# A change to a kernel

A Trainium2 kernel in Tile for eight cores. Each change is traced through the code before it is run; then its result is given, and at the end why.

## The inputs

From the reference program:

~~~python
kernel_name = 'mk_adaln_ffn_d2_seqx_r8_6ee376'
~~~

The reference program's inputs, by name, type and shape, before any split over the cores:

~~~text
x: bfloat16 [32, 128, 128]
fside_BxS_0: bfloat16 [32, 128]
cond_1024: bfloat16 [32, 128]
L0_cond_coeffs: bfloat16 [3, 3, 3]
L0_ffn_Wg: bfloat16 [128, 8]
L0_ffn_bg: bfloat16 [8]
L0_ffn_W1: bfloat16 [8, 128, 256]
L0_ffn_b1: bfloat16 [8, 256]
L0_ffn_W2: bfloat16 [8, 256, 128]
L0_ffn_b2: bfloat16 [8, 128]
L1_cond_Wx: bfloat16 [128, 128]
L1_cond_Wh: bfloat16 [128, 128]
L1_cond_b: bfloat16 [128]
L1_ffn_ln_scale: bfloat16 [128]
L1_ffn_ln_bias: bfloat16 [128]
L1_ffn_gate_w: bfloat16 [8, 128]
L1_ffn_Wg: bfloat16 [8, 128, 256]
L1_ffn_Wu: bfloat16 [8, 128, 256]
L1_ffn_Wd: bfloat16 [8, 256, 128]
L1_ffn_sWg: bfloat16 [128, 256]
L1_ffn_sWu: bfloat16 [128, 256]
L1_ffn_sWd: bfloat16 [256, 128]
~~~

## The kernel

This version passes the check below. Parts that the changes do not touch are left out, as marked.

~~~python
# ... lines 1 to 6 stand in the diff
AF = mybir.ActivationFunctionType
OP = mybir.AluOpType
AX = mybir.AxisListType
E = 8
D = 128
NB = 32
# ... lines 13 to 19 stand in the diff
        "x": (b, None, None),
        "fside_BxS_0": (b, None),
        "cond_1024": (b, None),
    }
def _bc(ap, n):
    return ap.unsqueeze(len(ap.shape)).to_broadcast(list(ap.shape) + [n])
def _top2_gates(nc, pool, pre, lg, inv_t, eps, gt, w):
    v = nc.vector
    t3 = lambda n: pool.tile([128, 2, E], F32, name=pre + n)
    t2 = lambda n: pool.tile([128, 2], F32, name=pre + n)
    z, s2, rd = t2("z"), t2("s2"), t2("rd")
    mx, d, th, sel, den, ex, es = (t3(n) for n in "mx d th sel den ex es".split())
    for r in range(2):
        v.max(out=mx[:, r, :], in_=lg[:, r, :])
    yield
    w.tensor_tensor(d[:], lg, _bc(mx[:, :, 0], E), OP.subtract)
    yield
    v.tensor_tensor(sel[:], lg, _bc(mx[:, :, 1], E), OP.is_ge)
    yield
    nc.scalar.activation(th[:], d[:], AF.Tanh, scale=0.5 * inv_t)
    yield
    v.tensor_scalar(den[:], th[:], -1.0, 1.0, OP.mult, OP.add)
    yield
    v.reciprocal(den[:], den[:])
    w.tensor_scalar(ex[:], th[:], 1.0, None, OP.add)
    yield
    w.tensor_tensor(ex[:], ex[:], den[:], OP.mult)
    yield
    w.tensor_tensor(es[:], ex[:], sel[:], OP.mult)
    yield
    v.tensor_reduce(z[:], ex[:], AX.X, OP.add)
    v.tensor_reduce(s2[:], es[:], AX.X, OP.add)
    yield
    v.scalar_tensor_tensor(rd[:], z[:], float(eps), s2[:], OP.mult, OP.add)
    yield
    v.reciprocal(rd[:], rd[:])
    yield
    w.tensor_tensor(gt, es[:], _bc(rd[:], E), OP.mult)
    yield
def kernel(tc, ins, outs):
    nc = tc.nc
    out = outs[0]
    v, s, pe, g = nc.vector, nc.scalar, nc.tensor, nc.gpsimd
    const_np = np.zeros((128, 152), ml_dtypes.bfloat16)
    const_np[:, :128] = np.eye(128)
    mask_np = np.zeros((128, 12), np.float32)
    for n in range(4):
        for a in range(3):
            for b in range(3):
                r = n * 9 + a * 3 + b
                mask_np[r, 0:4] = (a >= 1, a == 0, a == 2, a != 2)
                mask_np[r, 4:8] = (b >= 1, b == 0, b == 2, b != 2)
                mask_np[r, 8 + n] = 1
    const_np[:, 128:152] = mask_np.view(ml_dtypes.bfloat16)
    const_d = nc.inline_tensor(const_np, "constbf")
    with tc.sbuf_pool(name="const", bufs=1) as cp, tc.sbuf_pool(name="work", bufs=1) as wp, \
            tc.sbuf_pool(name="rot", bufs=3) as rp, tc.psum_pool(name="ps", bufs=1) as pp:
        def bank(i, shape=(128, 512), dt=F32, name="bk"):
            return pp.tile(list(shape), dt, name=name, tag=f"k{i}", bufs=1)
        s.preload_act_table(AF.Gelu)
# ... lines 80 to 82 left out
        CT = cp.tile([128, 152], BF, name="CT")
        nc.scalar.dma_start(out=CT[:], in_=const_d[:])
        nc.sync.dma_start(out=FC[0][:], in_=f[:, :].unsqueeze(1).to_broadcast([4, 9, 128]))
        I = CT[:, 0:128]
# ... lines 87 to 91 left out
        X = [cp.tile([128, 2, D], BF, name=f"X{h}") for h in range(2)]
        xv_ = [ins["x"][2 * h:2 * h + 2, :, :].flatten().rearrange("(p r d) -> p r d", p=128, r=2) for h in range(2)]
        Wx = cp.tile([128, 128], BF, name="Wx")
        Wh = cp.tile([128, 128], BF, name="Wh")
        nc.scalar.dma_start(out=X[0][:], in_=xv_[0])
# ... lines 97 to 101 left out
        bgp = cp.tile([128, 2, E], BF, name="bgp")
        v.memset(bgp[:], 0.0)
        nc.gpsimd.dma_start(out=bpad[0:1, :], in_=ins["L1_cond_b"][:].unsqueeze(0))
        nc.gpsimd.dma_start(out=X[1][:], in_=xv_[1])
        W1 = cp.tile([128, E, 256], BF, name="W1")
        W2 = cp.tile([128, E, 2, D], BF, name="W2")
        w1v = ins["L0_ffn_W1"][:, :, :].rearrange("e d h -> d e h")
        w2v = ins["L0_ffn_W2"][:, :, :].rearrange("e (p c) d -> p e c d", c=2)
        b1r = cp.tile([8, 256], BF, name="b1r")
        b2r = cp.tile([8, D], BF, name="b2r")
        nc.sync.dma_start(out=Wh[:], in_=ins["L1_cond_Wh"][:, :])
        nc.sync.dma_start(out=W1[:, 0:4, :], in_=w1v[:, 0:4, :])
        nc.sync.dma_start(out=b1r[:], in_=ins["L0_ffn_b1"][:, :])
        nc.sync.dma_start(out=W2[:, 0:4], in_=w2v[:, 0:4])
        nc.sync.dma_start(out=W1[:, 4:8, :], in_=w1v[:, 4:8, :])
        nc.sync.dma_start(out=W2[:, 4:8], in_=w2v[:, 4:8])
        nc.sync.dma_start(out=b2r[:], in_=ins["L0_ffn_b2"][:, :])
        Wg0 = cp.tile([128, E], BF, name="Wg0")
        nc.gpsimd.dma_start(out=Wg0[:], in_=ins["L0_ffn_Wg"][:, :])
        nc.gpsimd.dma_start(out=bgp[0:1, :, :], in_=ins["L0_ffn_bg"][:].unsqueeze(0).to_broadcast([2, E]).unsqueeze(0))
        hc4 = cp.tile([4, 128], BF, name="hc4")
        nc.gpsimd.dma_start(out=hc4[:], in_=c[:, :])
        gwr = cp.tile([8, 128], BF, name="gwr")
        nc.gpsimd.dma_start(out=gwr[:], in_=ins["L1_ffn_gate_w"][:, :])
        lnr = cp.tile([2, 128], BF, name="lnr")
        nc.gpsimd.dma_start(out=lnr[0:1, :], in_=ins["L1_ffn_ln_scale"][:].unsqueeze(0))
        nc.gpsimd.dma_start(out=lnr[1:2, :], in_=ins["L1_ffn_ln_bias"][:].unsqueeze(0))
        Wg = cp.tile([128, 9, 256], BF, name="Wg")
        Wu = cp.tile([128, 9, 256], BF, name="Wu")
        Wd = cp.tile([128, 9, 2, D], BF, name="Wd")
        nc.gpsimd.dma_start(out=Wg[:, 8, :], in_=ins["L1_ffn_sWg"][:, :])
        nc.gpsimd.dma_start(out=Wu[:, 8, :], in_=ins["L1_ffn_sWu"][:, :])
        nc.gpsimd.dma_start(out=Wd[:, 8], in_=ins["L1_ffn_sWd"][:, :].rearrange("(p c) d -> p c d", c=2))
        nc.gpsimd.dma_start(out=Wg[:, 0:8, :], in_=ins["L1_ffn_Wg"][:, :, :].rearrange("e d h -> d e h"))
        nc.gpsimd.dma_start(out=Wu[:, 0:8, :], in_=ins["L1_ffn_Wu"][:, :, :].rearrange("e d h -> d e h"))
        nc.gpsimd.dma_start(out=Wd[:, 0:8], in_=ins["L1_ffn_Wd"][:, :, :].rearrange("e (p c) d -> p e c d", c=2))
        e0 = cp.tile([128, 128], BF, name="e0")
        v.memset(e0[:], 0.0)
        v.memset(e0[0:1, :], 1.0)
        ones16 = cp.tile([128, 256], BF, name="ones16")
        v.memset(ones16[:], 1.0)
        one1 = cp.tile([128, 1], F32, name="one1")
        v.memset(one1[:], 1.0 / 128)
        mh = cp.tile([128, 2], F32, name="mh")
        g.memset(mh[:], -0.5)
        m128 = cp.tile([128, 128], F32, name="m128")
        g.memset(m128[:], 1.0 / 128)
        F36 = cp.tile([36, 3, 128], BF, name="F36")
        G36 = cp.tile([36, 2, 256], BF, name="G36")
        b1T = cp.tile([128, 2, 8], F32, name="b1T")
        h0T = cp.tile([128, 4], FP16, name="h0T")
        class Half:
            pass
        a, b = Half(), Half()
        for h, z in enumerate((a, b)):
            z.h = h
            z.xT = cp.tile([128, 256], BF, name=f"xT{h}")
            z.dW = cp.tile([128, 256], BF, name=f"dW{h}")
            z.gt0 = cp.tile([128, 2, E], F32, name=f"gtA{h}")
            z.gt1 = cp.tile([128, 2, E], F32, name=f"gtB{h}")
            z.yT = cp.tile([128, 256], BF, name=f"yT{h}")
            z.xp = cp.tile([128, 256], FP16, name=f"xp{h}")
# ... lines 164 to 170 stand in the diff
            wz = bank(k, name="wz")
            for _ in range(n):
                pe.matmul(wz[:], dz[:, 0:128], dz[:], start=True, stop=True)
        def powers():
            s.activation(y1[0][:], FC[0][:], AF.Identity, scale=mk[:, 0:1], bias=mk[:, 1:2])
            s.activation(y2[0][:], FC[0][:], AF.Identity, scale=mk[:, 2:3], bias=mk[:, 3:4])
            v.tensor_scalar(y1[1][:], FC[1][:], mk[:, 4:5], mk[:, 5:6], OP.mult, OP.add)
            v.tensor_scalar(y2[1][:], FC[1][:], mk[:, 6:7], mk[:, 7:8], OP.mult, OP.add)
            gtab(0)
            gtab(1)
            for i in (2, 1, 0):
                v.scalar_tensor_tensor(F36[:, i, :], y1[0][:], cf[:, i:i + 1], y2[0][:], OP.mult, OP.mult)
        def gtab(n):
            gv = G36[:, n // 2].rearrange("p (c n q) -> p n c q", c=2, n=2)[:, n % 2]
            v.scalar_tensor_tensor(gv, y1[1][:].rearrange("p (q c) -> p c q", c=2), mk[:, 8 + n:9 + n],
                                   y2[1][:].rearrange("p (q c) -> p c q", c=2), OP.mult, OP.mult)
        def transp(z):
            wps = bank((1, 4)[z.h], (128, 256), BF, name="wps")
            for r in range(2):
                pe.transpose(wps[:, r * 128:(r + 1) * 128], X[z.h][:, r, :], I)
            s.copy(z.xT[:], wps[:])
        def cond(z):
            h = z.h
            P01 = bank(6, (128, 2, 256), name="P01")
            P2 = bank(5, (128, 256), name="P2")
            for i in (2, 1, 0):
                pe.matmul(P2[:] if i == 2 else P01[:, i, :], F36[:, i, :], G36[:, h, :], start=True, stop=True)
            yield
            ta = wp.tile([128, 256], F32, name=f"ta{h}")
            v.tensor_tensor(ta[:], z.xT[:], P2[:], OP.mult)
            yield
            v.tensor_tensor(ta[:], ta[:], P01[:, 1, :], OP.add)
            yield
            v.tensor_tensor(ta[:], ta[:], z.xT[:], OP.mult)
            yield
            v.tensor_tensor(z.dW[:], ta[:], P01[:, 0, :], OP.add)
# ... lines 207 to 213 stand in the diff
                pe.matmul(lp[:, r, :], z.dW[:, r * 128:(r + 1) * 128], Wg0[:], start=False, stop=r == 1,
                          skip_group_check=True)
            lg = wp.tile([128, 2, E], F32, name=f"lg{h}")
            v.tensor_copy(lg[:], lp[:])
            yield
            yield from _top2_gates(nc, wp, f"a{h}", lg[:], 1.0 / 5.0, 1e-9, z.gt0[:], v)
            z.gb = wp.tile([128, 2, E], BF, name=f"gb0{h}")
# ... lines 221 to 245 stand in the diff
                for cc in range(2):
                    pe.matmul(dst[:, r, :], hh[:, cc, r * 128:(r + 1) * 128], W2[:, e, cc, :],
                              start=cc == 0, stop=cc == 1)
        def prod0(z, e):
            n = 1 if e >= 6 else 2
            z.pr[e] = rp.tile([128, n, 2, D], BF, name="pr", tag="pr")
            gv_ = z.gt0[:, :, e:e + n].rearrange("p r e -> p e r")
            src = z.oe.pop(e)[:]
            v.tensor_tensor(z.pr[e][:], src.unsqueeze(1) if n == 1 else src, _bc(gv_, D), OP.mult)
        def accum0(z, e):
            if z.yp is None:
                z.yp = bank(7, (128, 256), name="yp")
            pr = z.pr.pop(e)
            for k in range(1 if e >= 6 else 2):
                for r in range(2):
# ... lines 261 to 277 stand in the diff
                    prod0(z, 6)
                    accum0(z, 2)
                yield
                gelu0(z, e, 1)
# ... lines 282 to 289 stand in the diff
                yield
        def tail0(z):
            accum0(z, 4)
            yield
# ... lines 294 to 304 stand in the diff
            yield
            xp = bank(6 if z.h == 0 else 1, (128, 256), name="xp")
            pe.matmul(xp[:], Wx[:], z.xT[:], start=True, stop=False)
            pe.matmul(xp[:], bpad[:], ones16[:], start=False, stop=False)
            pe.matmul(xp[:], Wx[:], z.yT[:], start=False, stop=True)
            v.tensor_scalar(z.xp[:], xp[:], 60000.0, -60000.0, OP.min, OP.max)
            yield
        def classes(ap):
            return ap.rearrange("p (c n q ch) -> p ch c n q", c=2, n=2, ch=2)
        def sweep_bank(z, stop, k):
            ps = bank(k, (128, 8, 2, NB), name="step")
            xv = classes(z.xT[:])
            for ch in range(2):
                pe.matmul(ps[:, 2 * ch:2 * ch + 2], Wx[:], xv[:, ch], start=ch == 0, stop=False, skip_group_check=True)
            pe.matmul(ps[:, 0:4], bpad[:], ones16[:], start=False, stop=stop, skip_group_check=True)
            return ps
        def cls(ap, k):
            return ap.rearrange("p (c n q ch) -> p c ch n q", c=2, n=2, ch=2)[:, k % 2, k // 2]
        def steps(z, ps, prev, last, end, mid=None):
            for k in range(4):
                if prev is not None:
                    pe.matmul(ps[:, k], Wh[:], prev, start=False, stop=True, skip_group_check=True)
                if last:
                    dst = cls(z.H[:], k)
                elif k == 3:
                    dst = end[:, :, 1:1 + NB]
# ... lines 331 to 411 stand in the diff
                    hi, lo = fg[:, 0, :], fg[:, 1, :]
                    sv = sa[:].rearrange("p r d -> p (r d)")
                    v.tensor_copy(hi, sv)
                    v.tensor_tensor(lo, sv, hi, OP.subtract)
# ... lines 416 to 426 stand in the diff
            gw = cp.tile([128, 8], F32, name="gw")
            v.tensor_copy(gw[:], gwp)
            ln = cp.tile([128, 2], F32, name="ln")
            v.tensor_copy(ln[:], lnp)
            gs = cp.tile([128, 8], F32, name="gs")
            v.tensor_scalar(gs[:], gw[:], ln[:, 0:1], None, OP.mult)
# ... lines 433 to 441 stand in the diff
            v.tensor_copy(Rt[:, 0:8], gc[:])
            v.tensor_tensor(Rt[:, 9:17], gc[:], Rt[:, 0:8], OP.subtract)
            v.memset(Rt[:, 8:9], 1.0 / 128)
            v.tensor_copy(cb[:], cb_p)
# ... lines 446 to 457 stand in the diff
                pe.matmul(rl[:, r, 0:8], z.H[:, cs], Rt[:, 9:17], start=False, stop=False, skip_group_check=True)
# ... lines 459 to 465 stand in the diff
            w.tensor_tensor(var[:], rs[:, :, 9], var[:], OP.subtract)
            yield
            w.tensor_scalar(var[:], var[:], 1e-5, None, OP.add)
            yield
            g.tensor_tensor(var[:], var[:], mh[:], OP.pow)
            yield
            lg = wp.tile([128, 2, E], F32, name=f"lgb{h}")
            w.tensor_tensor(lg[:], rs[:, :, 0:8], _bc(var[:], E), OP.mult)
# ... lines 474 to 584 stand in the diff
            with tc.collective(replica_groups=[list(range(8))], shared_outs=[every[:]], sems=1) as cc_:
                (recv,) = cc_.sems
                cc_.remote_dma_broadcast_einops(every[:], z.mine[:].rearrange("p r d -> p (r d)"), remote_sem=recv,
                                                repeat="R p f -> S p R f")
                cc_.wait_inc(recv, 16, acquire=[every[:]])
            ov = out[:, :, :].rearrange("(R h n) t d -> h R (n t d)", R=8, h=2)[h].rearrange("R (p f) -> p R f", p=128)
            nc.sync.dma_start(out=ov, in_=every[:])
        def step(gen, n=1):
            ok = True
            for _ in range(n):
                ok = next(gen, 0) is None
            return ok
        def drain(*gens):
            gens = list(gens)
            while gens:
                gens = [q for q in gens if step(q)]
        ET = mybir.EngineType
        with tc.manual_schedule(engines={ET.PE, ET.Activation, ET.DVE}):
            warm(8)
            powers()
            transp(a)
            ca, cb_, ga, gb = cond(a), cond(b), guess(a), guess(b)
            step(ca)
            step(ga)
            transp(b)
            step(ca)
            warm(1)
            gtab(2)
            step(ga)
            step(gb)
            step(ca)
            b1p = bank(1, (128, 2, 8), name="b1p")
            for cc in range(2):
                pe.matmul(b1p[:, cc, :], b1r[:, cc::2], I[0:8, 0:8], start=True, stop=True)
            warm(1)
            step(ga)
            step(gb)
            step(ca)
            warm(1)
            drain(ca)
            v.tensor_copy(b1T[:], b1p[:])
# ... lines 626 to 632 stand in the diff
            step(l0a, 1)
            step(gb)
            gtab(3)
            step(rt, 2)
            h0p = bank(4, (128, 4), name="h0p")
            pe.matmul(h0p[:], hc4[:], I[0:4, 0:4], start=True, stop=True)
            v.tensor_scalar(h0T[:], h0p[:], 60000.0, -60000.0, OP.min, OP.max)
            for z in (a, b):
                for i in range(2):
                    g.tensor_copy(z.ends[i][:, :, 0:1], h0T[:, 2 * z.h:2 * z.h + 2].unsqueeze(2))
            step(l0a, 1)
            step(cb_)
            step(rt, 1)
            step(cb_)
            step(l0a, 1)
            step(rt, 3)
            step(cb_)
            step(rt, 2)
            step(l0a, 1)
            step(cb_)
            drain(rt)
            drain(cb_)
            rtb = router0(b)
# ... lines 656 to 727 stand in the diff
~~~

## The check

Each version is built for the chip and then run in the instruction-level simulator with its race detector on. The run must end, and the outputs must be finite and agree with the reference within bounds. A version can fail by a data race, a semaphore race, a deadlock, NaN or inf, wrong values, a read of memory that it has not written, or a refusal by the build. The simulator fills memory that was never written with NaN and refuses most reads of bytes that still belong to an earlier tile. Tile gives a tile its slot at its first write; tiles of one tag take their slots in the order in which the code first writes them, while other ready work may be reordered; a deadlock over slots is found when the kernel is built.

## Change 1, to the kernel above

~~~diff
--- before.py
+++ after.py
@@ -1,6 +1,6 @@
 import numpy as np
 import ml_dtypes
-from concourse import mybir
+from concourse import bass, mybir
 F32 = mybir.dt.float32
 BF = mybir.dt.bfloat16
 FP16 = mybir.dt.float16
@@ -13,7 +13,7 @@
 W = 2 * NB
 SWEEPS = 5
 TOL = 2.0 ** -9
-POOL_E = (4, 5)
+POOL_I = ((), (4, 6))
 def input_shard_spec():
     b = ("core_a", "core_b", "hbm")
     return {
@@ -164,7 +164,7 @@
             z.H = cp.tile([128, 256], FP16, name=f"H{h}")
             z.ends = [cp.tile([128, 2, NB + 1], FP16, name=f"end{h}{i}") for i in range(2)]
             z.mine = cp.tile([128, 2, D], BF, name=f"mine{h}")
-            z.oes = {}
+            z.yp, z.u, z.hh, z.oe, z.pr = None, {}, {}, {}, {}
         y1 = [wp.tile([36, 128], BF, name=f"y1{i}") for i in range(2)]
         y2 = [wp.tile([36, 128], BF, name=f"y2{i}") for i in range(2)]
         def warm(n, k=0):
@@ -207,7 +207,7 @@
             yield
         def router0(z):
             h = z.h
-            lp = bank(7, (128, 2, E), name="lp")
+            lp = bank((7, 6)[z.h], (128, 2, E), name="lp")
             pe.matmul(lp[:].rearrange("p r e -> p (r e)"), e0[:], bgp[:].rearrange("p r e -> p (r e)"), start=True,
                       stop=False, skip_group_check=True)
             for r in range(2):
@@ -221,25 +221,25 @@
             v.tensor_copy(z.gb[:], z.gt0[:])
             yield
         def gates_t(z):
-            gTp = bank(5 if z.h == 0 else 2, (8, 256), name="gTp")
+            gTp = bank((5, 6)[z.h], (8, 256), name="gTp")
             for r in range(2):
                 pe.matmul(gTp[:, r * 128:(r + 1) * 128], z.gb[:, r, :], I, start=True, stop=True)
             z.gT = wp.tile([8, 256], BF, name=f"gT{z.h}")
             v.tensor_copy(z.gT[:], gTp[:])
         def up0(z, e):
             z.u[e] = bank(e % 2, (128, 2, 256), name="u")
-            z.hh[e] = rp.tile([128, 2, 256], BF, name="h0", tag="h0")
+            z.hh[e] = rp.tile([128, 2, 256], BF, name="h0", tag="h0", bufs=5)
             for cc in range(2):
                 pe.matmul(z.u[e][:, cc, :], W1[:, e, cc::2], z.dW[:], start=True, stop=True)
         def gelu0(z, e, cc):
             s.activation(z.hh[e][:, cc, :], z.u[e][:, cc, :], AF.Gelu, bias=b1T[:, cc, e:e + 1])
         def down0(z, e):
             if e >= 6:
-                z.oe[e] = bank(((3, 4), (4, 0))[z.h][e - 6], (128, 2, D), name="oe")
+                z.oe[e] = bank(((3, 4), (2, 3))[z.h][e - 6], (128, 2, D), name="oe")
                 dst = z.oe[e]
             else:
                 if e % 2 == 0:
-                    z.oe[e] = bank(((3, 4, 2), (3, 4, 3))[z.h][e // 2], (128, 2, 2, D), name="oe")
+                    z.oe[e] = bank(((3, 4, 2), (2, 3, 4))[z.h][e // 2], (128, 2, 2, D), name="oe")
                 dst = z.oe[e - e % 2][:, e % 2]
             hh = z.hh.pop(e)
             for r in range(2):
@@ -261,17 +261,16 @@
                     pe.matmul(z.yp[:, r * 128:(r + 1) * 128], pr[:, k, r, :], I, start=e + k + r == 0, stop=False,
                               skip_group_check=True)
         def experts0(z):
-            z.yp, z.u, z.hh, z.oe, z.pr = None, {}, {}, {}, {}
             up0(z, 0)
             yield
-            prods = ({3: (0,), 4: (2,), 6: (4,)}, {4: (0,), 5: (2,), 6: (4,)})[z.h]
             for e in range(E):
                 gelu0(z, e, 0)
                 if e + 1 < E:
                     up0(z, e + 1)
-                if e == (6, 7)[z.h]:
+                else:
+                    up0(b, 0)
+                if e == 6:
                     gates_t(z)
-                if e == 6:
                     accum0(z, 0)
                 if e == 7:
                     down0(z, 6)
@@ -282,8 +281,8 @@
                 z.u.pop(e)
                 if 0 < e < 7:
                     down0(z, e - 1)
-                for p in prods.get(e, ()):
-                    prod0(z, p)
+                if e in (3, 4, 6):
+                    prod0(z, {3: 0, 4: 2, 6: 4}[e])
                 if e == 7:
                     down0(z, 7)
                     prod0(z, 7)
@@ -294,11 +293,12 @@
             pe.matmul(z.yp[:], b2r[:], z.gT[:], start=False, stop=False, skip_group_check=True)
             accum0(z, 6)
             yield
+            z.ps = sweep_bank(z, False, 5 + z.h)
+            yield
             accum0(z, 7)
             yv, pv = classes(z.yT[:]), classes(z.yp[:])
             for ch in range(2):
                 v.tensor_copy(yv[:, ch], pv[:, ch])
-            z.ps = sweep_bank(z, False, 5 if z.h == 0 else 2)
             yield
             for ch in range(2):
                 pe.matmul(z.ps[:, 2 * ch:2 * ch + 2], Wx[:], yv[:, ch], start=False, stop=False, skip_group_check=True)
@@ -331,81 +331,80 @@
                 else:
                     st = rp.tile([128, 2, NB], FP16, name="st", tag=f"st{z.h}")
                     dst = st[:]
+                if k == 3 and mid:
+                    mid()
                 s.activation(dst, ps[:, k], AF.Tanh)
                 prev = dst
-                if k == 2 and mid:
-                    mid()
                 yield
         def guess(z):
             yield from steps(z, sweep_bank(z, True, 2 + z.h), None, False, z.ends[1])
-        def fill(z, k):
-            ps = bank(k, (128, 8, 2, NB), name="step")
+        def fill(z, ps):
             xv = classes(z.xp[:])
             for ch in range(2):
                 pe.matmul(ps[:, 2 * ch:2 * ch + 2], I, xv[:, ch], start=ch == 0, stop=False, skip_group_check=True)
-            return ps
         def rnn(z):
-            def mid():
-                z.nps = fill(z, (6, 5)[w % 2])
             for w in range(SWEEPS):
-                yield from steps(z, z.ps, z.ends[(w + 1) % 2][:, :, 0:NB], w == SWEEPS - 1, z.ends[w % 2],
-                                 mid if w < SWEEPS - 1 else None)
-                z.ps = z.nps
+                h0, h1 = (slice(4 * q, 4 * q + 4) for q in (w % 2, 1 - w % 2))
+                yield from steps(z, z.ps[:, h0], z.ends[(w + 1) % 2][:, :, 0:NB], w == SWEEPS - 1, z.ends[w % 2],
+                                 (lambda: fill(z, z.ps[:, h1])) if w < SWEEPS - 1 else None)
         def verify(zs):
             d = wp.tile([128, 2, 2, NB - 1], F32, name="vd")
+            cn = wp.tile([128, 2], F32, name="vc")
             for z in zs:
                 v.tensor_tensor(d[:, z.h], cls(z.H[:], 3)[:, :, 0:NB - 1], z.ends[SWEEPS % 2][:, :, 1:NB], OP.subtract)
+                v.tensor_reduce(cn[:, z.h:z.h + 1], d[:, z.h].rearrange("p n q -> p (n q)"), AX.X, OP.max,
+                                apply_absolute_value=True)
+                v.tensor_scalar(cn[:, z.h:z.h + 1], cn[:, z.h:z.h + 1], TOL, None, OP.is_le)
                 yield
-            cn = wp.tile([128, 1], F32, name="vc")
-            v.tensor_reduce(cn[:], d[:].rearrange("p h n q -> p (h n q)"), AX.X, OP.max, apply_absolute_value=True)
-            v.tensor_scalar(cn[:], cn[:], TOL, None, OP.is_le)
-            yield
-            vp = bank(7, (1, 1), name="vp")
-            pe.matmul(vp[:], cn[:], m128[:, 0:1], start=True, stop=True)
+            vp = b.rl[0:1, 20:21]
+            for z in zs:
+                pe.matmul(vp, cn[:, z.h:z.h + 1], m128[:, 0:1], start=False, stop=z.h == 1, skip_group_check=True)
             bad = wp.tile([1, 1], mybir.dt.int32, name="bad")
-            v.tensor_scalar(bad[:], vp[:], 1.0, None, OP.is_lt)
+            v.tensor_scalar(bad[:], vp, 2.0, None, OP.is_lt)
             a.flag = nc.values_load(bad[:], skip_runtime_bounds_check_because="only compared with 0")
             yield
-        def redo(zs):
+        def redo(zs, k):
+            wg, wu = (t[:].rearrange("p e (j c) -> p c e j", c=2) for t in (Wg, Wu))
+            flat = lambda ap: ap.rearrange("p a j -> p (a j)")
             with tc.If(a.flag != 0):
                 for z in zs:
                     st = z.ends[SWEEPS % 2]
                     with tc.For_i(0, NB, 1):
-                        ps = fill(z, 7)
+                        ps = bank(k, (128, 8, 2, NB), name="step")
+                        fill(z, ps)
                         prev = st[:, :, 0:NB]
-                        for k in range(4):
-                            pe.matmul(ps[:, k], Wh[:], prev, start=False, stop=True, skip_group_check=True)
-                            prev = cls(z.H[:], k)
-                            s.activation(prev, ps[:, k], AF.Tanh)
+                        for q in range(4):
+                            pe.matmul(ps[:, q], Wh[:], prev, start=False, stop=True, skip_group_check=True)
+                            prev = cls(z.H[:], q)
+                            s.activation(prev, ps[:, q], AF.Tanh)
                         v.tensor_copy(st[:, :, 1:1 + NB], prev)
-                    drain(router1(z, 7, v))
+                    fgt = wp.tile([128, 2, 9], F32, name=f"fw{z.h}")
+                    drain(router1(z, k, v, fgt[:, :, 0:E], "f"))
+                    v.memset(fgt[:, :, E:E + 1], 1.0 - z.h)
                     sa = wp.tile([128, 2, D], F32, name=f"fa{z.h}")
-                    yb = bank(7, (128, 2, D), name="fy")
+                    yb = bank(k, (128, 2, D), name="fy")
                     for r in range(2):
                         pe.matmul(yb[:, r, :], z.yT[:, r * 128:(r + 1) * 128], I, start=True, stop=True)
                     v.tensor_copy(sa[:], yb[:])
                     fg = wp.tile([128, 2, 256], BF, name=f"fg{z.h}")
                     ft = wp.tile([128, 2, 256], BF, name=f"ft{z.h}")
-                    for e in range(9 - z.h):
-                        gp = bank(7, (128, 2, 256), name="fgp")
+                    with tc.For_i(0, 9, 1) as e:
+                        gp = bank(k, (128, 2, 256), name="fgp")
                         for cc in range(2):
-                            pe.matmul(gp[:, cc, :], Wg[:, e, cc::2], z.H[:], start=True, stop=True)
+                            pe.matmul(gp[:, cc, :], flat(wg[:, cc, bass.ds(e, 1), :]), z.H[:], start=True, stop=True)
                         s.activation(fg[:], gp[:], AF.Silu)
-                        up = bank(7, (128, 2, 256), name="fup")
+                        up = bank(k, (128, 2, 256), name="fup")
                         for cc in range(2):
-                            pe.matmul(up[:, cc, :], Wu[:, e, cc::2], z.H[:], start=True, stop=True)
+                            pe.matmul(up[:, cc, :], flat(wu[:, cc, bass.ds(e, 1), :]), z.H[:], start=True, stop=True)
                         v.tensor_tensor(ft[:], fg[:], up[:], OP.mult)
-                        po = bank(7, (128, 2, D), name="fo")
+                        po = bank(k, (128, 2, D), name="fo")
                         for r in range(2):
                             for cc in range(2):
-                                pe.matmul(po[:, r, :], ft[:, cc, r * 128:(r + 1) * 128], Wd[:, e, cc, :],
-                                          start=cc == 0, stop=cc == 1)
+                                pe.matmul(po[:, r, :], ft[:, cc, r * 128:(r + 1) * 128],
+                                          flat(Wd[:, bass.ds(e, 1), cc, :]), start=cc == 0, stop=cc == 1)
                         for r in range(2):
-                            if e == 8:
-                                v.tensor_tensor(sa[:, r, :], sa[:, r, :], po[:, r, :], OP.add)
-                            else:
-                                v.scalar_tensor_tensor(sa[:, r, :], po[:, r, :], z.gt1[:, r, e:e + 1], sa[:, r, :],
-                                                       OP.mult, OP.add)
+                            v.scalar_tensor_tensor(sa[:, r, :], po[:, r, :], fgt[:, r, bass.ds(e, 1)], sa[:, r, :],
+                                                   OP.mult, OP.add)
                     if z.h == 0:
                         v.tensor_tensor(z.mine[:], sa[:], X[0][:], OP.add)
                         continue
@@ -416,11 +415,9 @@
                     accf = z.acc[:].rearrange("p r d -> p (r d)")
                     pe.matmul(accf, I, hi, start=True, stop=False, skip_group_check=True)
                     pe.matmul(accf, I, lo, start=False, stop=False, skip_group_check=True)
-                    v.memset(z.gt1[:], 0.0)
-                    for p in z.pend:
-                        v.memset(p[:], 0.0)
+                    v.memset(Wd[:, 0:E], 0.0)
         def consts1():
-            cps = bank(2, name="cps")
+            cps = bank(0, name="cps")
             gwp, lnp = cps[:, 0:8], cps[:, 8:10]
             pe.matmul(gwp, gwr[:], I[0:8, 0:8], start=True, stop=True)
             pe.matmul(lnp, lnr[:], I[0:2, 0:2], start=True, stop=True)
@@ -433,9 +430,10 @@
             lnb = cp.tile([128, 128], F32, name="lnb")
             v.tensor_copy(lnb[:], ln[:, 1:2].to_broadcast([128, 128]))
             yield
-            cps = bank(3, name="cps")
+            cps = bank(4, name="cps")
             mean_p, cb_p = cps[:, 16:24], cps[:, 24:32]
             pe.matmul(mean_p, m128[:], gs[:], start=True, stop=True)
+            yield
             pe.matmul(cb_p, lnb[:], gw[:], start=True, stop=True)
             gc = cp.tile([128, 8], F32, name="gc")
             v.tensor_tensor(gc[:], gs[:], mean_p, OP.subtract)
@@ -446,12 +444,13 @@
             yield
         Rt = cp.tile([128, 17], BF, name="Rt")
         cb = cp.tile([128, 8], F32, name="cb")
-        def router1(z, k, w):
-            h = z.h
+        def router1(z, k, w, gt, pre=""):
+            h = f"{pre}{z.h}"
             hsq = wp.tile([128, 256], F32, name=f"hsq{h}")
             v.tensor_tensor(hsq[:], z.H[:], z.H[:], OP.mult)
             yield
-            rl = bank(k, (128, 2, 10), name="rl")
+            bk = z.rl = bank(k, (128, 32), name="rl")
+            rl = bk[:, 0:20].rearrange("p (r x) -> p r x", r=2)
             for r in range(2):
                 cs = slice(r * 128, (r + 1) * 128)
                 pe.matmul(rl[:, r, 0:9], z.H[:, cs], Rt[:, 0:9], start=r == 0, stop=False, skip_group_check=True)
@@ -459,7 +458,7 @@
                 pe.matmul(rl[:, r, 9:10], hsq[:, cs], one1[:], start=False, stop=r == 1, skip_group_check=True)
             yield
             rs = wp.tile([128, 2, 10], F32, name=f"rs{h}")
-            s.copy(rs[:], rl[:])
+            s.copy(rs[:], rl)
             var = wp.tile([128, 2], F32, name=f"var{h}")
             w.tensor_tensor(var[:], rs[:, :, 8], rs[:, :, 8], OP.mult)
             yield
@@ -474,111 +473,59 @@
             yield
             w.tensor_tensor(lg[:], lg[:], cb[:].unsqueeze(1).to_broadcast([128, 2, E]), OP.add)
             yield
-            yield from _top2_gates(nc, wp, f"b{h}", lg[:], 1.0, 1e-5, z.gt1[:], g)
-        ORDERS = [[8] + list(range(8)), list(range(8)) + [8]]
-        def g1(z, i):
-            z.gp[i] = bank(((0, 2), (5, 0))[z.h][i % 2], (128, 2, 256), name="gp")
-            for cc in range(2):
-                pe.matmul(z.gp[i][:, cc, :], Wg[:, ORDERS[z.h][i], cc::2], z.H[:], start=True, stop=True)
-        def u1(z, i):
-            z.up[i] = bank((1, 3)[(i + z.h) % 2], (128, 2, 256), name="up")
-            for cc in range(2):
-                pe.matmul(z.up[i][:, cc, :], Wu[:, ORDERS[z.h][i], cc::2], z.H[:], start=True, stop=True)
-        def experts1(z, rt):
-            nxt = lambda n: [next(rt, None) for _ in range(n)]
-            oe, ts, wait, pend = None, {}, [], []
-            z.pend = pend
-            z.gp, z.up, z.acc = {}, {}, None
-            ORDER = ORDERS[z.h]
-            n = len(ORDER)
-            def acc():
-                if z.acc is None:
-                    z.acc = bank(7 if z.h == 0 else 6, (128, 2, D), name="acc")
-                    for r in range(2):
-                        pe.matmul(z.acc[:, r, :], z.yT[:, r * 128:(r + 1) * 128], I, start=r == 0, stop=False,
-                                  skip_group_check=True)
-                return z.acc
-            def accum(last=False):
-                p = pend.pop(0)
-                accf = acc()[:].rearrange("p r d -> p (r d)")
-                for k in range(2):
-                    pe.matmul(accf, I, p[:, k].rearrange("p r d -> p (r d)"), start=False, stop=last and k == 1,
+            yield from _top2_gates(nc, wp, f"b{h}", lg[:], 1.0, 1e-5, gt, w)
+        class L1:
+            def __init__(self, z):
+                self.z, h = z, z.h
+                self.order = ([8] + list(range(8)), list(range(8)) + [8])[h]
+                self.gb, self.ub = ((0, 2), (2, 0))[h], ((1, 3), (3, 1))[h]
+                self.gp, self.up, self.sg, self.t, self.oe = {}, {}, {}, {}, {}
+                z.pend, z.acc = {}, None
+            def G(self, i):
+                p = self.gp[i] = bank(self.gb[i % 2], (128, 2, 256), name="gp")
+                for cc in range(2):
+                    pe.matmul(p[:, cc, :], Wg[:, self.order[i], cc::2], self.z.H[:], start=True, stop=True)
+            def U(self, i):
+                p = self.up[i] = bank(self.ub[i % 2], (128, 2, 256), name="up")
+                for cc in range(2):
+                    pe.matmul(p[:, cc, :], Wu[:, self.order[i], cc::2], self.z.H[:], start=True, stop=True)
+            def S(self, i):
+                self.sg[i] = rp.tile([128, 2, 256], BF, name="sg", tag="sg")
+                s.activation(self.sg[i][:], self.gp.pop(i)[:], AF.Silu)
+            def T(self, i):
+                t = self.t[i] = rp.tile([128, 2, 256], BF, name="t1", tag="t1", bufs=4)
+                if i in POOL_I[self.z.h]:
+                    us = rp.tile([128, 2, 256], BF, name="us", tag="us")
+                    s.copy(us[:], self.up.pop(i)[:])
+                    g.tensor_tensor(t[:], self.sg.pop(i)[:], us[:], OP.mult)
+                else:
+                    v.tensor_tensor(t[:], self.sg.pop(i)[:], self.up.pop(i)[:], OP.mult)
+            def acc(self):
+                z = self.z
+                z.acc = bank(7 - z.h, (128, 2, D), name="acc")
+                for r in range(2):
+                    pe.matmul(z.acc[:, r, :], z.yT[:, r * 128:(r + 1) * 128], I, start=r == 0, stop=False,
                               skip_group_check=True)
-            def prods():
-                while wait:
-                    pe_, po = wait.pop(0)
-                    p = rp.tile([128, 2, 2, D], BF, name="pr1", tag="pr")
-                    gv_ = z.gt1[:, :, pe_ - 1:pe_ + 1].rearrange("p r e -> p e r")
-                    v.tensor_tensor(p[:], po[:], _bc(gv_, D), OP.mult)
-                    pend.append(p)
-            def down(j):
-                nonlocal oe
-                e, t = ORDER[j], ts.pop(j)
-                if e == 8:
-                    for r in range(2):
-                        for cc in range(2):
-                            pe.matmul(acc()[:, r, :], t[:, cc, r * 128:(r + 1) * 128], Wd[:, e, cc, :],
-                                      start=False, stop=j == n - 1 and r + cc == 2, skip_group_check=True)
-                    return
-                if e % 2 == 0:
-                    oe = bank(4 if z.h == 0 else (2, 4)[e // 2 % 2], (128, 2, 2, D), name="oe1")
+            def D(self, i):
+                e, t = self.order[i], self.t.pop(i)
+                if e < 8 and e % 2 == 0:
+                    self.oe[e // 2] = bank(4 + e // 2 % 2, (128, 2, 2, D), name="oe1")
                 for r in range(2):
                     for cc in range(2):
-                        pe.matmul(oe[:, e % 2, r, :], t[:, cc, r * 128:(r + 1) * 128], Wd[:, e, cc, :],
-                                  start=cc == 0, stop=cc == 1)
-                if e % 2 == 1:
-                    wait.append((e, oe))
-            done = 0
-            g1(z, 0)
-            yield
-            u1(z, 0)
-            if z.h:
-                acc()
-            yield
-            for i in range(n):
-                e = ORDER[i]
-                sg = rp.tile([128, 2, 256], BF, name="sg", tag="sg")
-                ts[i] = rp.tile([128, 2, 256], BF, name="t1", tag="t1", bufs=4)
-                s.activation(sg[:], z.gp.pop(i)[:], AF.Silu)
-                if i + 1 < n:
-                    g1(z, i + 1)
-                nxt(0 if z.h else 1)
-                yield
-                if e in POOL_E:
-                    us = rp.tile([128, 2, 256], BF, name="us", tag="us")
-                    s.copy(us[:], z.up.pop(i)[:])
-                    g.tensor_tensor(ts[i][:], sg[:], us[:], OP.mult)
-                else:
-                    v.tensor_tensor(ts[i][:], sg[:], z.up.pop(i)[:], OP.mult)
-                if i + 1 < n:
-                    u1(z, i + 1)
-                if pend:
-                    accum()
-                lag = 2 if z.h == 0 or (i and ORDER[i - 1] in POOL_E) else 1
-                while done <= i - lag:
-                    down(done)
-                    done += 1
-                nxt(0 if z.h else 20 if i == 4 else 1)
-                if i >= 4:
-                    prods()
-                yield
-            if ORDER[-1] == 8:
-                prods()
-                while pend:
-                    accum()
-                while done < n:
-                    down(done)
-                    done += 1
-            else:
-                while done < n:
-                    down(done)
-                    done += 1
-                prods()
-                yield
-                while pend:
-                    accum(len(pend) == 1)
-            v.tensor_tensor(z.mine[:], z.acc[:], X[z.h][:], OP.add)
-            yield
+                        dst = self.z.acc[:, r, :] if e == 8 else self.oe[e // 2][:, e % 2, r, :]
+                        pe.matmul(dst, t[:, cc, r * 128:(r + 1) * 128], Wd[:, e, cc, :], start=e < 8 and cc == 0,
+                                  stop=e < 8 and cc == 1, skip_group_check=e == 8)
+            def P(self, k):
+                p = self.z.pend[k] = rp.tile([128, 2, 2, D], BF, name="pr1", tag="pr")
+                gv_ = self.z.gt1[:, :, 2 * k:2 * k + 2].rearrange("p r e -> p e r")
+                v.tensor_tensor(p[:], self.oe.pop(k)[:], _bc(gv_, D), OP.mult)
+            def A(self, k):
+                p = self.z.pend.pop(k)
+                for q in range(2):
+                    pe.matmul(self.z.acc[:].rearrange("p r d -> p (r d)"), I, p[:, q].rearrange("p r d -> p (r d)"),
+                              start=False, stop=k == 3 and q == 1, skip_group_check=True)
+            def fin(self):
+                v.tensor_tensor(self.z.mine[:], self.z.acc[:], X[self.z.h][:], OP.add)
         def ship(z):
             h = z.h
             every = cp.tile([128, 8, 256], BF, name=f"every{h}")
@@ -626,7 +573,7 @@
             step(ga)
             step(gb)
             warm(1)
-            l0a, l0b = experts0(a), experts0(b)
+            l0a = experts0(a)
             rt = router0(a)
             step(l0a, 1)
             step(rt, 1)
@@ -656,72 +603,140 @@
             cs = consts1()
             while 7 not in a.u:
                 step(l0a)
-            step(l0a)
-            step(l0b, 1)
-            drain(l0a)
+                step(rtb, 2)
+            drain(rtb)
+            step(l0a, 3)
+            gates_t(b)
             ta, tb = tail0(a), tail0(b)
             ra, rb = rnn(a), rnn(b)
+            def gl(e):
+                gelu0(b, e, 0)
+                gelu0(b, e, 1)
+                b.u.pop(e)
+            up0(b, 1)
+            gl(0)
             step(ta)
-            step(l0b, 1)
-            step(ta, 2)
-            step(l0b, 1)
+            up0(b, 2)
+            step(ta)
+            gl(1)
+            step(ta)
+            step(ta)
+            up0(b, 3)
+            down0(b, 0)
+            gl(2)
+            down0(b, 1)
+            gl(3)
             step(ta)
             step(ra)
-            step(l0b, 1)
+            up0(b, 4)
             step(ta)
-            n = 0
-            while step(l0b):
+            work = {
+                (4, 0): (lambda: down0(b, 2), lambda: prod0(b, 0)),
+                (4, 1): (lambda: up0(b, 5),),
+                (5, 0): (lambda: down0(b, 3), lambda: prod0(b, 2)),
+                (5, 1): (lambda: up0(b, 6),),
+                (6, 0): (lambda: down0(b, 4),),
+                (6, 1): (lambda: up0(b, 7), lambda: accum0(b, 0)),
+                (7, 0): (lambda: down0(b, 5), lambda: prod0(b, 4)),
+                (7, 1): (lambda: down0(b, 6), lambda: prod0(b, 6), lambda: accum0(b, 2)),
+            }
+            for e, cc in work:
+                gelu0(b, e, cc)
                 step(ra)
-                if n in (0, 1, 2, 3):
-                    step(rtb, 4)
-                if n == 6:
-                    step(cs)
-                n += 1
-            drain(rtb)
+                for w in work[e, cc]:
+                    w()
+            s.preload_act_table(AF.Silu)
+            down0(b, 7)
+            prod0(b, 7)
+            step(ra)
+            step(tb, 2)
+            step(ra)
             step(tb)
             step(ra)
-            step(tb, 2)
+            step(tb)
+            step(ra)
+            step(cs)
             step(ra)
             step(tb)
             step(rb)
             step(ra)
             step(tb)
-            for _ in range(2):
+            step(cs)
+            step(rb)
+            step(ra)
+            step(cs)
+            while step(ra):
                 step(rb)
                 warm(1, 4)
-                step(ra)
-                warm(1, 4)
-            step(cs)
-            while step(ra):
-                warm(1, 4)
-                step(rb)
-                warm(1, 4)
-            ra_, rb_ = router1(a, 7, v), router1(b, 6, g)
-            l1a, l1b = experts1(a, ra_), experts1(b, rb_)
-            s.preload_act_table(AF.Silu)
+            vf, ra_, rb_ = verify((a, b)), router1(a, 7, g, a.gt1[:]), router1(b, 6, g, b.gt1[:])
+            la, lb = L1(a), L1(b)
+            step(ra_)
+            la.G(0)
+            la.U(0)
+            step(ra_)
             step(rb)
             step(ra_, 1)
-            step(l1a, 1)
-            warm(1, 4)
-            step(ra_, 1)
-            step(l1a, 1)
-            step(ra_, 4)
-            while step(rb):
-                step(l1a)
-            vf = verify((a, b))
-            step(l1a)
+            la.S(0)
+            la.G(1)
+            la.acc()
+            n = 0
+            more = True
+            while n < 18:
+                i, odd = divmod(n, 2)
+                if n:
+                    more = step(rb)
+                    if not odd:
+                        la.S(i)
+                        if i < 8:
+                            la.G(i + 1)
+                        la.D(i - 1)
+                if odd:
+                    la.T(i)
+                    if i < 8:
+                        la.U(i + 1)
+                if n in (8, 12, 16):
+                    la.P(n // 4 - 2)
+                if n in (11, 15):
+                    la.A((n - 11) // 4)
+                if n < 11:
+                    step(ra_, 2)
+                else:
+                    drain(ra_)
+                n += 1
+            drain(rb)
+            step(rb_)
+            la.D(8)
+            la.P(3)
+            lb.G(0)
+            lb.U(0)
+            la.A(2)
             step(vf, 2)
-            step(rb_, 2)
-            step(l1a)
+            step(rb_)
             step(vf)
-            while step(l1a):
-                step(rb_)
-            drain(vf)
-            step(l1b, 2)
-            while step(rb_):
-                pass
-            step(l1b, 2)
-            redo((a, b))
+            step(rb_)
+            lb.acc()
+            la.A(3)
+            la.fin()
+            redo((a, b), 7)
             ship(a)
-            drain(l1b)
+            for i in range(9):
+                lb.S(i)
+                if i < 8:
+                    lb.G(i + 1)
+                if i:
+                    lb.D(i - 1)
+                step(rb_, 3)
+                lb.T(i)
+                if i < 8:
+                    lb.U(i + 1)
+                if i == 3:
+                    drain(rb_)
+                    lb.P(0)
+                if i in (4, 6, 8):
+                    lb.P(i // 2 - 1)
+                if i in (4, 6, 8):
+                    lb.A(i // 2 - 2)
+            lb.D(8)
+            lb.A(3)
+            lb.fin()
             ship(b)
~~~

### Trace

1. The hunks, in order.
 - Import of `bass`; `POOL_E` becomes `POOL_I`.
 - The dictionaries and `z.yp` move into the `Half` setup.
 - `lp` uses bank 7 for a and 6 for b; `gTp` uses 5 and 6; tag `h0` gets bufs=5; `oe` banks for b become 2, 3, 4, then 2, 3.
 - `experts0` runs for a only and issues `up0(b, 0)` at e=7.
 - `tail0` opens the sweep bank (5+h) one segment earlier.
 - `steps`/`fill`/`rnn` alternate halves of one bank.
 - `verify` writes into `b.rl[0:1, 20:21]`; `redo` loops over experts at run time.
 - `consts1` uses banks 0 and 4 and has one more yield.
 - `router1` gets a target argument `gt` and a 32-column bank tile.
 - `experts1` becomes class `L1` with G, U, S, T, D, P, A.
 - The main sequence is rewritten by hand.

2. Half-bank sweeps. `fill` issues its first matmul with `start=ch == 0` into the bank that still holds sweep w's results. Does that destroy them? At w=0, h0 is 0:4 and h1 is 4:8. `mid()` runs at k=3, after the PE's last `start=False` matmul of that half. The Trainium skill's PSUM page says that `first_mm` clears the bits of the whole bank but not the data. The tanh of k=3 thus still reads good values. In h1 the bits are then clear, ch=0 overwrites columns 4:6 and ch=1 overwrites 6:8, and the next `Wh` matmuls add. At w=1 the halves swap; at w=4 `mid` is None. `h1` is read while the same w is current. Closed.

3. Layer 0 of a. The printed steps take `l0a` through e=1; `while 7 not in a.u` then runs from e=2 first half to e=6 first half, nine trips. `step(rtb, 2)` gives 18 steps for the 14 segments of `router0`. `step(l0a, 3)` ends e=7, with `up0(b, 0)` on bank 0 after `a.u[6]` was read. Tag `pr` (bufs=3): the fourth tile, `prod0(6)`, follows `accum0(0)`; the fifth, `prod0(7)`, follows `accum0(2)`. Closed.

4. Layer 0 of b and both tails. `up0(b,1)` on bank 1 follows `a.u[7]`; `up0(b,2)` on bank 0 follows `gl(0)`. `down0(b,0)` on bank 2 follows `prod0(a,4)`; `down0(b,2)` on bank 3 follows `prod0(a,6)`; `down0(b,4)` on bank 4 follows `prod0(a,7)`. `yp` of b on bank 7 opens at (6,1), after a's `yT` copies. The a tail takes six steps: sweep bank 5 opens after `gTp` was copied, and `xp` on bank 6 after b's `gTp`. `z.xp` of a is written before `ra` step 4, the first `fill`. For b, `tb` reaches its sixth step before `rb` step 4. Live `h0` tiles never exceed three. Closed.

5. `consts1`. It has three segments, and `step(cs)` appears three times. Bank 0 follows `b.u[6]`, and bank 4 follows `prod0(b,4)`. `Rt` and `cb` are written in segment 3, before `router1(a)` issues its matmuls. `rnn(a)` has 20 steps: 1 + 8 + 7 + 4 in the `while`. Closed.

6. When is `a.gt1` written? Segments of `router1`: 1 `hsq`; 2 `rl` matmuls; 3 `s.copy(rs[:], rl)` and the square; 4 subtract; 5 add 1e-5; 6 pow; 7 `lg` product; 8 add `cb`. Then `_top2_gates` adds twelve: 9 max, 10 `d`, 11 `sel`, 12 tanh, 13 `den`, 14 reciprocal and `ex`, 15 `ex` product, 16 `es`, 17 reduces, 18 `rd`, 19 `v.reciprocal(rd[:], rd[:])`, 20 `w.tensor_tensor(gt, es[:], _bc(rd[:], E), OP.mult)`. The write of `a.gt1` is in segment 20.

7. When is `a.gt1` first read? `la.P(0)` runs `gv_ = self.z.gt1[:, :, 2 * k:2 * k + 2]` into `v.tensor_tensor(p[:], self.oe.pop(k)[:], _bc(gv_, D), OP.mult)`. Before the loop, `ra_` has had `step(ra_)`, `step(ra_)`, `step(ra_, 1)`: 3 segments. Inside, `if n < 11: step(ra_, 2)` stands at the end of the body, after `if n in (8, 12, 16): la.P(n // 4 - 2)`.
 - End of n=0: 5. End of n=1: 7. End of n=4: 13. End of n=7: 19.
 - At n=8, `la.P(0)` is issued with 19 segments done, and the following `step(ra_, 2)` issues segment 20.

 So the read of `a.gt1[:, :, 0:2]` precedes its write by one segment in the code's order.

8. Could an earlier line have written these bytes? `z.gt1` is a `const` tile of its own name, `gtB0`. `router0` writes `z.gt0`. The memset `v.memset(z.gt1[:], 0.0)` was in `redo` and is removed, and ran late anyway. `redo` writes `fgt`, not `gt1`. No printed line writes `gtB0` before n=8. Could reordering help? Dependencies follow the order in which the code issues accesses: the later Pool write becomes write-after-read behind this DVE read, so no legal schedule puts it first. DVE is also under `manual_schedule`. The suspicion holds: the DVE product reads memory that was never written.

9. Later reads. `P(1)` at n=12 and `P(2)` at n=16 come after segment 20 and after `drain(ra_)`, which first runs at n=11. For b, `rb_` has 3 steps before the last loop and 12 by i=3, then `drain(rb_)` precedes `lb.P(0)`. Only a's first product is early.

10. Remaining places. `acc` of a on bank 7 opens after `s.copy(rs[:], rl)`; `oe1` on bank 5 opens at n=8 after `rnn(a)` has ended. `vp` is column 20 of `b.rl`: its bits were cleared by the `start=r == 0` matmul, so the first of the two matmuls overwrites and the second adds; `rl` exists at `rb_` step 2, before the third `vf` step. `lb.acc()` on bank 6 follows `rb_` step 3, which copies `rl`, and the `bad` read. `POOL_I` products for b go through `us` in SBUF, so GpSimd touches no PSUM. The `bass.ds` operands in `redo` rest on builder behaviour that the lines do not show.

11. Weighing. Bank order, tag rotation and half-bank bits hold where traced. One fault is certain on every schedule: at n=8 the DVE reads `a.gt1` before segment 20 of `router1(a)` has been issued. As the tile takes its slot at its first write, the builder might instead report this as an ordering cycle, and NaN in `pr1` would be the downstream sign. The first and most direct form is a read of memory never written, so the version is forecast to fail in that way.

Verdict before the run: it reads memory that it has not written, or goes out of bounds (chance of passing: 4 in 100).

### Result

The version read memory that it had not written, or went out of bounds.

~~~text
concourse.bass_interp.WorkerFailure: Worker process crashed during simulation: 1 (exit code 1), 2 (exit code 1), 3 (exit code 1), 4 (exit code 1), 5 (exit code 1), 6 (exit code 1), 7 (exit code 1), 8 (exit code 1)
Worker 1 raised RuntimeError: Attempt to read data for sbuf tensor gtB0_177 (id: 40) accessed memory that's uninitialized
(The other workers' errors are in this exception's `raised`, and on stderr.)
~~~

## Trying a fix

Step 7 of the trace found this fault: `gtB0_177` is `a.gt1`, read by `la.P(0)` at n=8 with 19 of 20 `router1(a)` segments issued. One more segment is needed before the loop; `lb.P(0)` already follows `drain(rb_)`.

~~~diff
--- before.py
+++ after.py
@@ -676,5 +676,5 @@
             step(ra_)
             step(rb)
-            step(ra_, 1)
+            step(ra_, 2)
             la.S(0)
             la.G(1)
~~~

Four segments before the loop and two at the end of each of n=0 to 7 make 20, so the Pool write of `a.gt1` precedes `la.P(0)` at n=8. No bank or rotating tile changes its order, since the moved segments use work tiles of their own after the `rs` copy. The remaining risk is a second fault behind the first, most likely in the late `vp` column or the runtime expert slices of `redo`. Chance of passing: 77 in 100.

The patched version passed the check.

The run confirms that `step(ra_, 2)` before `la.S(0)` removes the refused read and that no fault behind it fails the check; the patched version was not run on a chip. This cures the fault with one router segment issued earlier and nothing of the change undone. The hand-counted margin is zero: the final write is issued at the close of n=7. Moving `la.P(0)` later is another place.

## Why change 1 failed

The deciding rule is Tile's: Tile takes dependencies from the order in which the code issues accesses, so a write issued after a read of the same bytes can only come behind that read, and here the simulator refused the read.

Before the change, the main sequence issued the first segments of the router of half a and `experts1` issued the rest: `nxt(0 if z.h else 20 if i == 4 else 1)` exhausted it just before `if i >= 4:` let `prods()` run.

A chip would be harmed: the program holds the same order, so the first pair of expert outputs would be scaled by whatever bytes lie in that SBUF. Not run on a chip.

The trace in hindsight. Steps 6 and 7 decided it; recounted, both hold, and step 8 rightly finds no earlier writer.

Step 5 holds: "`rnn(a)` has 20 steps: 1 + 8 + 7 + 4 in the `while`". The printed `step(ra)` calls are 1 before `work`, 8 inside it and 7 between `work` and the `while`, which leaves 4.

Step 9's counts for b hold: 3 before, then 3 per trip, which makes 12 at the end of i=2 and 15 in i=3 before the drain; its "12 by i=3" is right only before that trip's own steps.

The result settles step 11's doubt: the build accepted the order and the simulator refused the read. The passing run of the patched version also settles the `bass.ds` operands for the build.

To carry over. When a generator-driven schedule is rewritten by hand, count the yields up to the write of each result and compare them with the steps issued before its first reader, including whether the step stands before or after the reader within the same trip.
